# A change to a kernel

A Trainium2 kernel in raw Bass. Each change is traced through the code before it is run; then its result is given, and at the end why.

## The inputs

From the reference program:

~~~python
kernel_name = 'mk_decoder_preln_d2_seqx_r8_a07fb5'
~~~

The reference program's inputs, by name, type and shape:

~~~text
x: float32 [1, 1024, 128]
ctx_768: float32 [1, 6404, 96]
L0_attn_w_q: float32 [128, 128]
L0_attn_w_k: float32 [128, 128]
L0_attn_w_v: float32 [128, 128]
L0_attn_w_o: float32 [128, 128]
L0_xattn_wq: float32 [128, 128]
L0_xattn_bq: float32 [128]
L0_xattn_wk: float32 [96, 128]
L0_xattn_bk: float32 [128]
L0_xattn_wv: float32 [96, 128]
L0_xattn_bv: float32 [128]
L0_xattn_wo: float32 [128, 128]
L0_xattn_bo: float32 [128]
L0_ffn_rw1: float32 [128, 512]
L0_ffn_rb1: float32 [512]
L0_ffn_rw2: float32 [512, 8]
L0_ffn_rb2: float32 [8]
L0_ffn_W1: float32 [8, 128, 512]
L0_ffn_b1: float32 [8, 512]
L0_ffn_W2: float32 [8, 512, 128]
L0_ffn_b2: float32 [8, 128]
L1_attn_Wq: float32 [128, 128]
L1_attn_bq: float32 [128]
L1_attn_Wdown: float32 [128, 32]
L1_attn_bdown: float32 [32]
L1_attn_Wup: float32 [32, 256]
L1_attn_bup: float32 [256]
L1_attn_Wout: float32 [128, 128]
L1_attn_bout: float32 [128]
L1_xattn_w_q: float32 [128, 1024]
L1_xattn_w_kv: float32 [96, 2048]
L1_xattn_w_out: float32 [1024, 128]
L1_xattn_b_out: float32 [128]
L1_ffn_Wg: float32 [128, 8]
L1_ffn_bg: float32 [8]
L1_ffn_W1: float32 [8, 128, 512]
L1_ffn_W2: float32 [8, 512, 128]
L1_ffn_W3: float32 [8, 128, 512]
~~~

## The kernel

This version passes the check below. Parts that the changes do not touch are left out, as marked.

~~~python
from contextlib import ExitStack
import numpy as np
import concourse.bass as bass
from concourse import mybir
from concourse.alu_op_type import AluOpType as ALU
F32, BF16, F32R = mybir.dt.float32, mybir.dt.bfloat16, mybir.dt.float32r
ACT = mybir.ActivationFunctionType
AX = mybir.AxisListType.X
P = 128
T, D = 1024, 128
TT = T // P
HALF = 512
HALVES = T // HALF
HEADS, DH = 16, D // 16
NCTX, DC = 6404, 96
KT = -(-NCTX // P)
NPAD = KT * P
# ... lines 18 to 20 left out
GROUP = 4
GROUPS = HEADS // GROUP
# ... lines 23 to 26 left out
DH2 = 64
FF, FC, EXPERTS = 512, 4, 8
LATENT = 32
class Mem:
# ... lines 31 to 37 left out
    def sb(self, name, shape, dtype=F32):
        return self.stack.enter_context(self.nc.sbuf_tensor(f"{self.prefix}_{name}", shape, dtype))
    def sem(self, name):
        self.sems.append(self.nc.alloc_semaphore(name=f"{self.prefix}_{name}"))
        return self.sems[-1]
def chained(engine, sem):
    count = [0]
# ... lines 45 to 49 left out
def flat(t):
    return t.rearrange("p a b -> p (a b)")
# ... lines 52 to 61 left out
        turned, copied = m.sem("turned"), m.sem("copied")
# ... lines 63 to 98 left out
    RING = 3
# ... lines 100 to 109 left out
        v_filled, v_copied, ones_set = s.sem("v_filled"), s.sem("v_copied"), s.sem("ones_set")
# ... lines 111 to 193 left out
def attend_small_heads(nc, name, PS, ident, kparts, qparts, Vall, Kst, Qst, Vst, O, nkeys, masks, spare=None):
    scale = 1.0 / float(np.sqrt(DH))
    causal = masks is not None
    NT = -(-nkeys // P)
    NCH = -(-nkeys // HALF)
    PIECE = 4
    PIECES = -(-NCH // PIECE)
    UNITS = GROUPS * HALVES
    QT = HALF // P
    RING, PV, SIDE, BANKS = 3, 4, 5, 3
    AHEAD = 4 if causal else 10
# ... lines 205 to 210 left out
        items = []
# ... lines 212 to 221 left out
    STEPS = base[UNITS]
    unit_of = [n for n in range(UNITS) for _ in range(tiles_of(n))]
    maxima = [item for n in range(UNITS) for item in items_of(n)]
    ends = [len([i for i in maxima if i[1] <= n]) for n in range(UNITS)]
    lead = ends[0] + AHEAD
    first = maxima[:ends[0]] + [("t", 0, 0), ("t", 0, 1)] + maxima[ends[0]:lead]
    plan, taken, turned = [], lead, 1
    for j in range(STEPS):
        n = unit_of[j]
        goal = ends[n + 1] + AHEAD if n + 1 < UNITS else len(maxima)
        before = ends[n] + AHEAD
        goal = before + -(-(goal - before) * (j + 1 - base[n]) // tiles_of(n))
        goal = min(len(maxima), goal)
        items = maxima[taken:goal]
# ... lines 236 to 241 left out
        taken = max(taken, goal)
# ... lines 243 to 245 left out
    last_items = [("o", UNITS - 1)]
    order = first + [item for items in plan for item in items] + last_items
    assert [i for i in order if i[0] == "m"] == maxima
    place, freed, n_dve, n_neg = {}, [], 0, 0
    for item in order:
# ... lines 251 to 262 left out
    def bank(p):
        return SIDE + p % BANKS
# ... lines 265 to 267 left out
    with ExitStack() as stack:
        m = Mem(nc, stack, name)
        prob = m.sb("prob", [P, RING, GROUP, HALF])
        top_piece = m.sb("top_piece", [P, 2, 4 * QT, NCH])
        top = m.sb("top", [P, 2, 4 * QT])
# ... lines 273 to 277 left out
        max_scored, dve_freed, top_ready = m.sem("max_scored"), m.sem("dve_freed"), m.sem("top_ready")
        top_turned, negated = m.sem("top_turned"), m.sem("negated")
        scored, exped, pv_done = m.sem("scored"), m.sem("exped"), m.sem("pv_done")
# ... lines 281 to 316 left out
        def _(pe):
            def wait_place(p):
                if p >= BANKS:
                    who, count = freed[p - BANKS]
                    pe.wait_ge(dve_freed if who == "dve" else negated, count)
            def take(item):
                p, n = place[item], item[1]
                g = n // HALVES
                if item[0] == "m":
                    c, a, qt, w = item[2:]
# ... lines 327 to 340 left out
                    for s in range(2):
                        rows = slice(64 * s, 64 * s + 64)
                        i = pe.matmul(PS[:, bank(p + s), 0:w], Qst[rows, g % 2, a, at:at + P],
                                      Kst[rows, g % 2, a, c * HALF:c * HALF + w], start=True, stop=True,
                                      tile_position=(64 * s, 0))
# ... lines 346 to 369 left out
            def score(j, a):
                n, e = unit_of[j], 2 * j + a
                g, kt = n // HALVES, j - base[n]
                if kt == 0 and a == 0:
                    pe.wait_ge(negated, 4 * (n + 1))
                if e >= 2:
                    pe.wait_ge(exped, e - 1)
                first_col = kt * P - n % HALVES * HALF
                masked = causal and first_col >= 0
                for s in range(2):
                    rows = slice(64 * s, 64 * s + 64)
                    i = pe.matmul(PS[:, 2 * (e % 2) + s, :], Kst[rows, g % 2, a, kt * P:(kt + 1) * P],
                                  Qst[rows, g % 2, a, cols(n)], start=True, stop=not masked, tile_position=(64 * s, 0))
                if masked:
                    identb, _, by_key = masks
                    for s in range(2):
                        i = pe.matmul(PS[:, 2 * (e % 2) + s, :], identb[:, :],
                                      by_key[:, HALF - P - first_col:2 * HALF - P - first_col], start=False, stop=True)
                i.then_inc(scored, 1)
            def weigh(j):
                n = unit_of[j]
                kt = j - base[n]
                pe.wait_ge(exped, 2 * (j + 1))
                if kt == 0:
                    if n >= 1:
                        pe.wait_ge(out_copied, n)
                    if n % HALVES == 0:
                        pe.wait_ge(staged, n // HALVES + 1)
                for k in range(GROUP):
                    i = pe.matmul(PS[32 * k:32 * k + 32, PV, :], Vst[:, kt, k, :], prob[:, j % RING, k, :],
                                  start=(kt == 0), stop=(kt == tiles_of(n) - 1), tile_position=(0, 32 * k))
                i.then_inc(pv_done, 1)
            for item in first:
                take(item)
            for j in range(STEPS):
                score(j, 0)
                score(j, 1)
                items = plan[j]
# ... lines 408 to 417 left out
        def _(act):
            def negate(item):
                n, a = item[1], item[2]
                act.wait_ge(top_turned, turn_number[item] + 1)
                for s in range(2):
                    r = 64 * s + ROW
                    act.activation(Qst[r:r + 1, n // HALVES % 2, a, cols(n)], PS[r:r + 1, bank(place[item]), :], ACT.Copy,
                                   scale=-1.0).then_inc(negated, 1)
            def copy_out(n):
                act.wait_ge(pv_done, base[n + 1])
                if n >= 1:
                    act.wait_ge(out_turned, n)
                act.activation(heads_out[:, :], PS[:, PV, :], ACT.Copy).then_inc(out_copied, 1)
# ... lines 431 to 450 left out
        def _(dve):
            def take(item):
                p, n = place[item], item[1]
                if item[0] == "m":
                    c, a, qt, w = item[2:]
# ... lines 456 to 464 left out
                elif item[0] == "o":
# ... lines 466 to 469 left out
                    turned = PS[:, bank(p), :].rearrange("p (t j c) -> p t j c", t=QT, j=GROUP)
# ... lines 471 to 474 left out
                    dve.tensor_tensor(out.rearrange("p t (j d) -> p t j d", d=DH), turned[:, :, :, 0:DH],
                                      inv[:, :, :].unsqueeze(3).to_broadcast([P, QT, GROUP, DH]),
                                      ALU.mult).then_inc(dve_freed, 1)
            dve.memset(top_piece[:, :, :, :], MASKED).then_inc(pieces_set, 1)
# ... lines 479 to 486 left out
def project_out(nc, name, PS, O, x, w, bias_row, ones_row, ident):
    with ExitStack() as stack:
        m = Mem(nc, stack, name)
        OT = m.sb("OT", [P, T])
        turned, copied, summed, added = m.sem("turned"), m.sem("copied"), m.sem("summed"), m.sem("added")
        block = stack.enter_context(nc.Block())
        @block.tensor
        def _(pe):
            for t in range(TT):
                i = pe.transpose(PS[:, t // 4, (t % 4) * P:(t % 4 + 1) * P], O[:, t, :], ident[:, :])
                if t % 4 == 3:
                    i.then_inc(turned, 1)
            pe.wait_ge(copied, 2)
# ... lines 500 to 504 left out
            i.then_inc(summed, 1)
        @block.scalar
        def _(act):
            for b in range(2):
                act.wait_ge(turned, b + 1)
                act.activation(OT[:, b * HALF:(b + 1) * HALF], PS[:, b, :], ACT.Copy).then_inc(copied, 1)
        @block.vector
# ... lines 512 to 520 stand in the diff
        if n < TT:
            return engine.tensor_tensor(buffer.rearrange("p (h g d) -> p h g d", h=HEADS, g=HEADS),
                                        q[:, t, :, :].unsqueeze(2).to_broadcast([P, HEADS, HEADS, DH]),
                                        k[:, t, :, :].unsqueeze(1).to_broadcast([P, HEADS, HEADS, DH]), ALU.mult)
        return engine.tensor_tensor(buffer.rearrange("p (h d g) -> p h d g", h=HEADS, d=DH),
                                    att[:, t, :, :].unsqueeze(2).to_broadcast([P, HEADS, DH, HEADS]),
                                    v[:, t, :, :].rearrange("p g d -> p d g").unsqueeze(1).to_broadcast(
                                        [P, HEADS, DH, HEADS]), ALU.mult)
    with ExitStack() as stack:
        m = Mem(nc, stack, name)
        wq, wdown = m.sb("wq", [P, D]), m.sb("wdown", [P, LATENT])
# ... lines 532 to 534 left out
        raw_q, raw_k = m.sb("raw_q", [P, TT, D]), m.sb("raw_k", [P, TT, HEADS, DH])
        v = m.sb("v", [P, TT, HEADS, DH])
        q, k = m.sb("q", [P, TT, HEADS, DH]), m.sb("k", [P, TT, HEADS, DH])
        t1, t2 = m.sb("t1", [P, TT, HEADS, HQ]), m.sb("t2", [P, TT, HEADS, HQ])
        u1, u2 = m.sb("u1", [P, TT, HEADS, HQ]), m.sb("u2", [P, TT, HEADS, HQ])
# ... lines 540 to 545 stand in the diff
        multiplied, reduced, shifted, exped, divided = (
            m.sem("multiplied"), m.sem("reduced"), m.sem("shifted"), m.sem("exped"), m.sem("divided"))
        block = stack.enter_context(nc.Block())
        @block.sync
        def _(sp):
# ... lines 551 to 556 stand in the diff
            for hf in range(HALVES):
                i = pe.matmul(PS[0:LATENT, hf, :], wdown[:, :], xnT[:, hf * HALF:(hf + 1) * HALF],
                              start=True, stop=True)
            i.then_inc(lat_filled, 1)
            for t in range(TT):
                at = PS[:, 2 + t // 4, (t % 4) * P:(t % 4 + 1) * P]
                pe.matmul(at, xnT[:, t * P:(t + 1) * P], wq[:, :], start=True, stop=False)
                i = pe.matmul(at, ones_row, bq[:, :], start=False, stop=True)
            i.then_inc(filled, 1)
            pe.wait_ge(lat_ready, 1)
            pe.wait_ge(one_set, 1)
            for t in range(TT):
# ... lines 569 to 574 stand in the diff
            act.activation(latent[0:LATENT, :], flat(PS[0:LATENT, 0:2, :]), ACT.Identity,
                           bias=bdown[:, :]).then_inc(lat_ready, 1)
            act.wait_ge(filled, 1)
            act.activation(flat(raw_q[:, :, :]), flat(PS[:, 2:4, :]), ACT.Copy).then_inc(copied, 1)
            act.wait_ge(filled, 2)
# ... lines 580 to 588 stand in the diff
            x1, x2 = src[:, :, :, 0:HQ], src[:, :, :, HQ:DH]
            step(engine.tensor_tensor(a, x1, cos, ALU.mult))
            step(engine.tensor_tensor(b, x2, sin, ALU.mult))
# ... lines 592 to 594 left out
            engine.tensor_tensor(dst[:, :, :, HQ:DH], a, b, ALU.add).then_inc(done, 1)
        @block.gpsimd
        def _(pool):
            pool.memset(latent[LATENT:LATENT + 1, :], 1.0).then_inc(one_set, 1)
            pool.wait_ge(copied, 2)
# ... lines 600 to 610 left out
        def _(dve):
            step = chained(dve, chain)
            dve.wait_ge(copied, 1)
# ... lines 614 to 616 left out
            def reduce(n):
                if n < TT:
                    out, last = att[:, n, :, :].rearrange("p h g -> p (h g)"), DH
                else:
                    out, last = O[:, n - TT, :], HEADS
                if n in of_pool:
                    i = of_pool.index(n)
                    dve.wait_ge(multiplied, i + 1)
                    dve.tensor_reduce(out, prod[:, i % 2, :].rearrange("p (a c) -> p a c", c=last), AX,
                                      ALU.add).then_inc(reduced, 1)
# ... lines 627 to 634 left out
            rows = att[:, :, :, :].rearrange("p t h g -> p (t h) g")
# ... lines 636 to 640 left out
            dve.wait_ge(exped, 1)
            step(dve.tensor_reduce(totr, rows, AX, ALU.add))
            step(dve.reciprocal(totr, totr))
            dve.tensor_tensor(rows, rows, totr.unsqueeze(2).to_broadcast([P, TT * HEADS, HEADS]),
                              ALU.mult).then_inc(divided, 1)
# ... lines 646 to 652 stand in the diff
    MF = -(-NCTX // HALF)
# ... lines 654 to 660 stand in the diff
    maxima = [("m", n, c, qt) for n in range(UNITS) for c in range(MF) for qt in range(QT)]
    PER_UNIT = MF * QT
    first = [("q", 0), ("k", 0, 0), ("q", 1)]
# ... lines 664 to 703 stand in the diff
        if item[0] in ("m", "y"):
# ... lines 705 to 725 stand in the diff
        return slice(f * HALF, min(NPAD, (f + 1) * HALF))
    with ExitStack() as stack:
        m = Mem(nc, stack, name)
# ... lines 729 to 747 stand in the diff
        @block.gpsimd
# ... lines 749 to 766 stand in the diff
                pool.wait_ge(exped, j + 1)
                if kt == 1:
# ... lines 769 to 775 stand in the diff
            def load_in(p):
                cols = slice(p * P, (p + 1) * P)
                sp.dma_start(wk[:, p % 2, :], A["x1_wk"][:, cols]).then_inc(in_loaded[p % 2], 16)
# ... lines 779 to 801 stand in the diff
                if kind in ("m", "y"):
                    wait_place(at + 1)
                if kind == "m":
                    c, qt = item[2:]
                    p = n // HALVES
                    w = min(HALF, NCTX - c * HALF)
                    if qt == 0:
                        if c == 0:
                            pe.wait_ge(hi_copied, hi_count[("q", n)])
                        if n % HALVES == 0:
                            pe.wait_ge(hi_copied, hi_count[("k", p, c)])
                    for s in range(2):
                        ins = pe.matmul(PS[:, bank(at + s), 0:w], q_hi[strip(s), n % QBUFS, qt * P:(qt + 1) * P],
# ... lines 815 to 827 stand in the diff
                        pe.wait_ge(in_loaded[p % 2], 32 * (p // 2 + 1))
                    ins = pe.matmul(PS[:, bank(at), :], wq[:, p % 2, :], xnT[:, hf * HALF:(hf + 1) * HALF],
                                    start=True, stop=True)
                elif kind == "k":
                    p, f = n, item[2]
                    if f == 0:
                        pe.wait_ge(in_loaded[p % 2], 32 * (p // 2 + 1))
# ... lines 835 to 856 stand in the diff
                                            outU[strip(s), n % 2, qt * P:(qt + 1) * P],
                                            wo[strip(s), n // HALVES % 2, :], start=True, stop=True,
                                            tile_position=(s * DH2, 0))
                ins.then_inc(side_filled, 1)
            def score(j):
                n, kt = j // KT, j % KT
                p, hf, b = n // HALVES, n % HALVES, 2 * (j % 2)
# ... lines 864 to 870 stand in the diff
                keys = slice(kt * P, (kt + 1) * P)
                for k, q, start in ((k_hi, q_hi, True), (k_hi, q_lo, False), (k_lo, q_hi, False)):
# ... lines 873 to 909 stand in the diff
            pe.wait_ge(bo_loaded, 16)
            for t in range(TT):
                i = pe.matmul(PS[:, t // 4, (t % 4) * P:(t % 4 + 1) * P], ones_row, bo[:, :], start=True, stop=True)
            i.then_inc(bias_summed, 1)
        @block.scalar
# ... lines 915 to 921 stand in the diff
                    act.activation(q_hi[:, n % QBUFS, :], PS[:, bank(at), :], ACT.Copy).then_inc(hi_copied, 1)
                elif kind == "k":
# ... lines 924 to 955 stand in the diff
                at, kind, n = place[item], item[0], item[1]
                if kind == "m":
                    c, qt = item[2:]
                    w = min(HALF, NCTX - c * HALF)
                    dve.wait_ge(side_filled, filled_count[item])
                    for s in range(2):
                        dve.tensor_reduce(top_piece[:, n % 2, s * QT + qt, c:c + 1], PS[:, bank(at + s), 0:w], AX,
# ... lines 963 to 970 stand in the diff
                                      ALU.subtract).then_inc(dve_freed, 1)
                elif kind == "k":
                    c = chunk(item[2])
                    dve.wait_ge(hi_copied, hi_count[item])
                    dve.tensor_tensor(k_lo[:, n % 2, c], PS[:, bank(at), 0:c.stop - c.start],
                                      k_hi[:, n % 2, c].bitcast(F32), ALU.subtract).then_inc(dve_freed, 1)
                elif kind == "s":
                    dve.wait_ge(side_filled, filled_count[item])
                    if n >= 1:
                        dve.wait_ge(dve_freed, dve_count[("y", n - 1, 1)])
                        dve.wait_ge(added, n * 2 * (QT - 1))
                    dve.reciprocal(inv[:, :], PS[:, bank(at), 0:2 * QT]).then_inc(dve_freed, 1)
                elif kind == "y":
                    dve.wait_ge(side_filled, filled_count[item])
                    dve.wait_ge(dve_freed, dve_count[("s", n)])
                    for s in range(2):
                        if s == 1:
                            dve.wait_ge(dve_freed, dve_count[item + (0,)])
                            dve.wait_ge(added, (n * 2 + 1) * (QT - 1))
                        for j in range(QT):
                            t = n % HALVES * QT + j
                            i = dve.scalar_tensor_tensor(x[:, t, :], PS[:, bank(at + s), j * D:(j + 1) * D],
                                                         inv[:, s * QT + j:s * QT + j + 1], x[:, t, :],
                                                         ALU.mult, ALU.add)
                            i.then_inc(*((added, 1) if j < QT - 1 else (dve_freed, 1)))
            def copy_out(n):
                dve.wait_ge(pv_done, (n + 1) * KT)
                if n >= 2:
                    dve.wait_ge(side_filled, filled_count[("y", n - 2)])
# ... lines 1000 to 1015 stand in the diff
            dve.wait_ge(bias_summed, 1)
            dve.wait_ge(dve_freed, dve_count[last_items[-1] + (1,)])
            dve.wait_ge(added, UNITS * 2 * (QT - 1))
            dve.tensor_tensor(flat(x[:, :, :]), flat(x[:, :, :]), flat(PS[:, 0:2, :]), ALU.add).then_inc(bias_added, 1)
def experts(nc, name, PS, ident, xn, xnT, x, A, ones_row, second):
    W = 3
    with ExitStack() as stack:
# ... lines 1023 to 1037 left out
        order, hot1, hot2, key = (m.sb(n, [P, TT, EXPERTS]) for n in ("order", "hot1", "hot2", "key"))
# ... lines 1039 to 1050 left out
        def _(sp):
            sp.dma_start(bias_g[:, :], A[name + "_bg"]).then_inc(small, 16)
            if second:
                sp.dma_start(wg[:, 0, :], A[name + "_wg"]).then_inc(small, 16)
# ... lines 1055 to 1157 left out
        def _(dve):
# ... lines 1159 to 1185 left out
            with dve.Fori(0, EXPERTS // 2) as i2:
                for u in range(2):
                    e = i2 * 2 + u
                    gate = gates[:, :, bass.ds(e, 1)].to_broadcast([P, TT, D])
                    if second:
                        dve.tensor_tensor(xs[:, :, :], xn[:, :, :], gate, ALU.mult).then_inc(xs_ready, 1)
# ... lines 1192 to 1197 left out
                        dve.tensor_tensor(flat(x[:, :, :]), flat(x[:, :, :]), flat(PS[:, 4:6, :]),
                                          ALU.add).then_inc(y_scaled, 1)
                        dve.wait_ge(y_scaled, e + 1)
                    else:
# ... lines 1202 to 1205 left out
                        dve.tensor_tensor(x[:, :, :], x[:, :, :], scaled[:, :, :], ALU.add).then_inc(y_added, 1)
                        dve.wait_ge(y_added, e + 1)
def decoder(nc, A, out):
    with ExitStack() as stack:
        m = Mem(nc, stack, "k")
        PS = stack.enter_context(nc.psum_tensor("PS", [P, 8, HALF], F32))
        x, xn, xnT = m.sb("x", [P, TT, D]), m.sb("xn", [P, TT, D]), m.sb("xnT", [P, T])
        O = m.sb("O", [P, TT, D])
        ident, identb = m.sb("ident", [P, P]), m.sb("identb", [P, P], BF16)
        ones = m.sb("ones", [1, P])
        ones_row = ones[:, :]
# ... lines 1217 to 1222 stand in the diff
            c = Mem(nc, s_cross, "cross")
            cw, wkv, bq, bo = (c.sb("w", [P, 2, D]), c.sb("wkv", [DC + 1, 2, D]), c.sb("bq", [P, 1]),
                               c.sb("bo", [1, D]))
            Kcross, Qcross = c.sb("Kstack", [P, 2, 2, NPAD], BF16), c.sb("Qstack", [P, 2, 2, T], BF16)
            Vcross = c.sb("Vst", [P, KT, GROUP, 32])
            ctx_loaded, cross_cleared = c.sem("ctx_loaded"), c.sem("cleared")
            def ones_rows(pool, stack_, s, keys, done):
                r = 64 * s + ROW
                return pool.memset(stack_[r:r + 1, :, :, 0:keys], 1.0).then_inc(done, 1)
# ... lines 1232 to 1244 left out
            with ExitStack() as s0:
# ... lines 1246 to 1251 left out
                with ExitStack() as s1:
# ... lines 1253 to 1256 left out
                    def _(sp):
                        sp.dma_start(x[:, :, :], A["x"].rearrange("(t p) d -> p t d", p=P)).then_inc(loaded, 16)
                        sp.dma_start(w[:, :, :], A["self_w"]).then_inc(loaded, 16)
                        for dst, src in ((cw[:, :, :], "x0_w"), (wkv[:, :, :], "x0_wkv"), (bq[:, :], "x0_bq"),
                                         (bo[:, :], "x0_bo")):
                            sp.dma_start(dst, A[src]).then_inc(ctx_loaded, 16)
# ... lines 1263 to 1314 left out
        with ExitStack() as s0:
            a = Mem(nc, s0, "mla")
            wout, bout = a.sb("wout", [P, D]), a.sb("bout", [1, D])
            with ExitStack() as s1:
                b = Mem(nc, s1, "start2")
                loaded = b.sem("loaded")
                block = s1.enter_context(nc.Block())
                @block.sync
                def _(sp):
# ... lines 1324 to 1333 stand in the diff
            b = Mem(nc, s1, "end")
            stored = b.sem("stored")
            block = s1.enter_context(nc.Block())
# ... lines 1337 to 1340 left out
def layouts(i):
    def arr(n):
        return np.asarray(i[n])
    def rows(a, c):
        return a.reshape(c, P, -1).transpose(1, 0, 2)
    z = np.zeros
    ctxT = z((DC + 1, NPAD), np.float32)
# ... lines 1348 to 1374 left out
def kernel(**inputs):
# ... lines 1376 to 1378 left out
    arrays, A = {}, {}
    for name, a in layouts(inputs).items():
        a = np.ascontiguousarray(a)
        arrays[f"in_{name}"] = a
        A[name] = nc.dram_tensor(f"in_{name}", a.shape, mybir.dt.from_np(a.dtype), kind="ExternalInput").ap()
# ... lines 1384 to 1387 left out
~~~

## The check

Each version is built for the chip and then run in the instruction-level simulator with its race detector on. The run must end, and the outputs must be finite and agree with the reference within bounds. A version can fail by a data race, a semaphore race, a deadlock, NaN or inf, wrong values, a read of memory that it has not written, or a refusal by the build. The simulator fills memory that was never written with NaN and refuses most reads of bytes that still belong to an earlier tile.

## Change 1, to the kernel above

~~~diff
--- before.py
+++ after.py
@@ -512,9 +512,12 @@
         def _(dve):
             dve.wait_ge(summed, 1)
             dve.tensor_tensor(flat(x[:, :, :]), flat(x[:, :, :]), flat(PS[:, 2:4, :]), ALU.add).then_inc(added, 1)
-def attend_over_heads(nc, name, PS, xnT, O, A, ones_row):
+def attend_over_heads(nc, name, PS, xnT, O, A, ones_row, ctxT, values):
     HQ = DH // 2
     of_pool = [n for n in range(2 * TT) if n % 3 != 2]
+    VF, STAGES, BEFORE_EXP = -(-KT // 4), 5, 48
+    tiles = [(c, kt) for c in range(2) for kt in range(KT)]
+    pieces = [(c, f) for c in range(2) for f in range(VF)]
     SCORES_OF_POOL = len([n for n in of_pool if n < TT])
     def product(engine, n, buffer, q, k, att, v):
         t = n % TT
@@ -540,6 +543,9 @@
         prod = m.sb("prod", [P, 3, HEADS * HEADS * DH])
         att = m.sb("att", [P, TT, HEADS, HEADS])
         top, total = m.sb("top", [P, TT, HEADS]), m.sb("total", [P, TT, HEADS])
+        wv, stage = m.sb("wv", [DC, HEADS * DH2]), m.sb("stage", [P, STAGES, 4, 4, P])
+        v_loaded, v_filled, v_copied = m.sem("v_loaded"), m.sem("v_filled"), m.sem("v_copied")
+        v_stored = [m.sem(f"v_stored{i}") for i in range(STAGES)]
         loaded, one_set, lat_ready = m.sem("loaded"), m.sem("one_set"), m.sem("lat_ready")
         lat_filled, filled, copied = m.sem("lat_filled"), m.sem("filled"), m.sem("copied")
         chain, pchain, q_ready, k_ready = m.sem("chain"), m.sem("pchain"), m.sem("q_ready"), m.sem("k_ready")
@@ -551,6 +557,16 @@
             for dst, src in ((wq[:, :], A["mla_wq"]), (wdown[:, :], A["mla_wdown"]), (wup[:, :], A["mla_wup"]),
                              (bq[:, :], A["mla_bq"]), (bdown[:, :], A["mla_bdown"]), (trig[:, :, :, :], A["trig"])):
                 sp.dma_start(dst, src).then_inc(loaded, 16)
+            sp.dma_start(wv[:, :], A["x1_wv"]).then_inc(v_loaded, 16)
+            done = 0
+            for i, (c, f) in enumerate(pieces):
+                k = min(4, KT - 4 * f)
+                done += k
+                sp.wait_ge(v_copied, done)
+                sp.dma_start(values[4 * c:4 * c + 4, :, 4 * f:4 * f + k, :].rearrange("q p t d -> p q t d"),
+                             stage[:, i % STAGES, :, 0:k, :]).then_inc(v_stored[i % STAGES], 16)
+            for i in range(STAGES):
+                sp.wait_ge(v_stored[i], 16 * len(pieces[i::STAGES]))
         @block.tensor
         def _(pe):
             pe.wait_ge(loaded, 96)
@@ -569,6 +585,13 @@
                 i = pe.matmul(PS[:, 4 + t // 2, (t % 2) * 2 * D:(t % 2 + 1) * 2 * D], latent[:, t * P:(t + 1) * P],
                               wup[:, :], start=True, stop=True)
             i.then_inc(filled, 1)
+            pe.wait_ge(copied, 3)
+            pe.wait_ge(v_loaded, 16)
+            for i, (c, kt) in enumerate(tiles):
+                if i >= 8:
+                    pe.wait_ge(v_copied, i - 7)
+                pe.matmul(PS[:, i % 8, :], ctxT[0:DC, kt * P:(kt + 1) * P], wv[:, c * HALF:(c + 1) * HALF],
+                          start=True, stop=True).then_inc(v_filled, 1)
         @block.scalar
         def _(act):
             act.wait_ge(lat_filled, 1)
@@ -580,9 +603,21 @@
             kv = PS[:, 4:8, :].rearrange("p b (u h c) -> p (b u) h c", u=2, h=HEADS)
             act.activation(raw_k[:, :, :, :], kv[:, :, :, 0:DH], ACT.Copy).then_inc(copied, 1)
             act.activation(v[:, :, :, :], kv[:, :, :, DH:2 * DH], ACT.Copy).then_inc(copied, 1)
+            def keep(i):
+                c, kt = tiles[i]
+                piece = pieces.index((c, kt // 4))
+                act.wait_ge(v_filled, i + 1)
+                if kt % 4 == 0 and piece >= STAGES:
+                    act.wait_ge(v_stored[piece % STAGES], 16 * (piece // STAGES))
+                act.activation(stage[:, piece % STAGES, :, kt % 4, :],
+                               PS[:, i % 8, :].rearrange("p (q d) -> p q d", q=4), ACT.Copy).then_inc(v_copied, 1)
+            for i in range(BEFORE_EXP):
+                keep(i)
             act.wait_ge(shifted, 1)
             a = att[:, :, :, :].rearrange("p t h g -> p (t h g)")
             act.activation(a, a, ACT.Exp, scale=1.0 / float(np.sqrt(DH))).then_inc(exped, 1)
+            for i in range(BEFORE_EXP, len(tiles)):
+                keep(i)
         def rope(engine, step, dst, src, a, b, done):
             cos = trig[:, 0, :, :].unsqueeze(2).to_broadcast([P, TT, HEADS, HQ])
             sin = trig[:, 1, :, :].unsqueeze(2).to_broadcast([P, TT, HEADS, HQ])
@@ -646,7 +681,7 @@
             dve.wait_ge(divided, 1)
             for n in range(TT, 2 * TT):
                 reduce(n)
-def attend_wide_heads(nc, name, PS, ident, ctxT, xnT, x, O, A, ones_row):
+def attend_wide_heads(nc, name, PS, ident, ctxT, xn, xnT, x, O, A, ones_row, values):
     scale = DH2 ** -0.5
     KF = -(-NPAD // HALF)
     VF = -(-KT // 4)
@@ -654,7 +689,7 @@
     PAIRS = HEADS // 2
     UNITS = PAIRS * HALVES
     QT = HALF // P
-    RING, PV, SIDE, BANKS, QBUFS = 6, 4, 5, 3, 3
+    RING, PV, SIDE, BANKS, QBUFS, VBUFS = 6, 4, 5, 3, 3, 3
     AHEAD = 6
     STEPS = UNITS * KT
     PSf = PS[:, :, :].rearrange("p a b -> p (a b)")
@@ -664,40 +699,34 @@
     for c in range(MF):
         first += [("k", 0, c + 1)] if c + 1 < KF else []
         first += maxima[c * QT:(c + 1) * QT]
-    first += [("v", 0, 0), ("t", 0)] + maxima[PER_UNIT:PER_UNIT + AHEAD]
-    plan, taken, turned = [], PER_UNIT + AHEAD, 1
+    first += [("t", 0)] + maxima[PER_UNIT:PER_UNIT + AHEAD]
+    tiled, whole, taken, turned = [], [], PER_UNIT + AHEAD, 1
     for j in range(STEPS):
         n, kt = j // KT, j % KT
         p = n // HALVES
-        items = []
-        goal = PER_UNIT * (n + 1) + AHEAD + -(-PER_UNIT * (kt + 1) // KT)
-        for item in maxima[taken:goal]:
-            items.append(item)
-        taken = min(len(maxima), max(taken, goal))
-        if n + 1 < UNITS and turned == n + 1 and taken >= PER_UNIT * (n + 2) + 2:
+        if j % 2 == 0:
+            tiled.append([])
+            whole.append([])
+        goal = min(len(maxima), PER_UNIT * (n + 1) + AHEAD + -(-PER_UNIT * (kt + 1) // KT))
+        tiled[-1] += maxima[taken:goal]
+        taken = max(taken, goal)
+        items = whole[-1]
+        if n + 1 < UNITS and turned == n + 1 and (taken >= PER_UNIT * (n + 2) + 2 or kt == KT - 1):
             items.append(("t", n + 1))
             turned += 1
-        elif n + 1 < UNITS and turned == n + 1 and kt == KT - 1:
-            items.append(("t", n + 1))
-            turned += 1
-        if n >= 1 and kt == 7:
+        if n >= 1 and kt == 3:
             items.append(("s", n - 1))
-        if n >= 1 and kt == 9:
+        if n >= 1 and kt == 5:
             items.append(("y", n - 1))
-        if kt % 4 == 2 and kt + 2 < KT:
-            items.append(("v", n, kt // 4 + 1))
-        if kt == KT - 1 and n + 1 < UNITS:
-            items.append(("v", n + 1, 0))
         if kt == 20 and n + 2 < UNITS:
             items.append(("q", n + 2))
         f = (kt - 3) // 6 if n % HALVES == 0 else 8 + (kt - 1) // 6
         if p + 1 < PAIRS and kt == (6 * f + 3 if n % HALVES == 0 else 6 * (f - 8) + 1) and 0 <= f < KF:
             items.append(("k", p + 1, f))
-        plan.append(items)
     last_items = [("s", UNITS - 1), ("y", UNITS - 1)]
-    order = first + [item for items in plan for item in items] + last_items
+    order = first + [item for items in zip(tiled, whole) for part in items for item in part] + last_items
     place, freed = {}, []
-    dve_count, negated_count, value_count = {}, {}, {}
+    dve_count, negated_count = {}, {}
     hi_count = {}
     for item in order:
         place[item] = len(freed)
@@ -705,21 +734,26 @@
             freed += [("dve", len(dve_count) + 1), ("dve", len(dve_count) + 2)]
             dve_count[item + (0,)], dve_count[item + (1,)] = len(dve_count) + 1, len(dve_count) + 2
         elif item[0] == "t":
-            negated_count[item] = 2 * len(negated_count) + 2
+            negated_count[item] = len(negated_count) + 1
             freed.append(("negated", negated_count[item]))
-        elif item[0] == "v":
-            value_count[item] = len(value_count) + 1
-            freed.append(("values", value_count[item]))
         else:
             dve_count[item] = len(dve_count) + 1
             freed.append(("dve", dve_count[item]))
         if item[0] in ("q", "k"):
             hi_count[item] = len(hi_count) + 1
     filled_count = {item: i + 1 for i, item in enumerate(order)}
+    def dve_adds(j):
+        return j % KT % 4 == 3 and 7 <= j % KT
+    sum_count, by_pool, by_dve = [], 0, 0
+    for j in range(STEPS):
+        by_pool, by_dve = by_pool + (not dve_adds(j)), by_dve + dve_adds(j)
+        sum_count.append(by_dve if dve_adds(j) else by_pool)
+    pool_sums = [len([j for j in range((n + 1) * KT) if not dve_adds(j)]) for n in range(UNITS)]
+    dve_sums = [len([j for j in range((n + 1) * KT) if dve_adds(j)]) for n in range(UNITS)]
     def bank(at):
         return SIDE + at % BANKS
     def value_slot(n, f):
-        return (n * VF + f) % 2
+        return (n * VF + f) % VBUFS
     def strip(s):
         return slice(s * DH2, (s + 1) * DH2)
     def chunk(f):
@@ -729,19 +763,22 @@
         k_hi, k_lo = m.sb("k_hi", [P, 2, NPAD], F32R), m.sb("k_lo", [P, 2, NPAD], F32R)
         q_hi, q_lo = m.sb("q_hi", [P, QBUFS, HALF], F32R), m.sb("q_lo", [P, QBUFS, HALF], F32R)
         minus_max, key_ones = m.sb("minus_max", [P, 2, HALF], F32R), m.sb("key_ones", [P, 2, P], F32R)
-        vals = m.sb("vals", [P, 2, 4, P])
-        wk, wq, wv = m.sb("wk", [DC, 2, P]), m.sb("wq", [P, 2, P]), m.sb("wv", [DC, 2, P])
+        vals = m.sb("vals", [P, VBUFS, 4, P])
+        wk, wq = m.sb("wk", [DC, 2, P]), m.sb("wq", [P, 2, P])
         wo, bo, ones_col = m.sb("wo", [P, 2, D]), m.sb("bo", [1, D]), m.sb("ones_col", [P, 1])
         prob, total = m.sb("prob", [P, RING, 2, HALF]), m.sb("total", [P, 2, 2, HALF])
-        top_piece, top = m.sb("top_piece", [P, 2, 2 * QT, MF]), m.sb("top", [P, 2, 2 * QT])
+        top_piece, top = m.sb("top_piece", [P, 2, 2 * QT, MF]), m.sb("top", [P, QT, P])
+        total_dve = flat(xn[:, :, :]).rearrange("p (s q) -> p s q", s=2)
         inv = m.sb("inv", [P, 2 * QT])
         outU = O[:, :, :].rearrange("p (u t) d -> p u (t d)", u=2)
         ones_set, bo_loaded = m.sem("ones_set"), m.sem("bo_loaded")
         in_loaded, out_loaded = ([m.sem("in_loaded0"), m.sem("in_loaded1")],
                                  [m.sem("out_loaded0"), m.sem("out_loaded1")])
         side_filled, hi_copied, dve_freed = m.sem("side_filled"), m.sem("hi_copied"), m.sem("dve_freed")
-        negated, values_copied, top_ready = m.sem("negated"), m.sem("values_copied"), m.sem("top_ready")
-        scored, exped, pv_done, summed = m.sem("scored"), m.sem("exped"), m.sem("pv_done"), m.sem("summed")
+        negated, top_ready = m.sem("negated"), m.sem("top_ready")
+        vals_loaded = [m.sem(f"vals_loaded{i}") for i in range(VBUFS)]
+        scored, exped, pv_done = m.sem("scored"), m.sem("exped"), m.sem("pv_done")
+        summed, dve_summed = m.sem("summed"), m.sem("dve_summed")
         out_copied, added = m.sem("out_copied"), m.sem("added")
         bias_summed, bias_added = m.sem("bias_summed"), m.sem("bias_added")
         block = stack.enter_context(nc.Block())
@@ -749,18 +786,18 @@
         def _(pool):
             pool.memset(key_ones[:, :, :].bitcast(F32), 0.0).then_inc(ones_set, 1)
             pool.wait_ge(ones_set, 1)
-            pool.memset(minus_max[:, :, :].bitcast(F32), 0.0).then_inc(ones_set, 1)
+            pool.memset(top[:, :, :], 0.0).then_inc(ones_set, 1)
             pool.wait_ge(ones_set, 2)
-            for s in range(2):
-                r = slice(s * DH2, s * DH2 + 1)
+            for g in range(4):
+                r = slice(g * 32, g * 32 + 1)
                 pool.memset(key_ones[r, 0, :].bitcast(F32), 1.0).then_inc(ones_set, 1)
-                pool.wait_ge(ones_set, 2 * s + 3)
+                pool.wait_ge(ones_set, 2 * g + 3)
                 pool.memset(key_ones[r, 1, 0:LAST_ROWS].bitcast(F32), 1.0).then_inc(ones_set, 1)
-                pool.wait_ge(ones_set, 2 * s + 4)
+                pool.wait_ge(ones_set, 2 * g + 4)
             pool.memset(ones_col[:, :], 1.0).then_inc(ones_set, 1)
             for j in range(STEPS):
                 n, kt = j // KT, j % KT
-                if kt == 0:
+                if kt == 0 or dve_adds(j):
                     continue
                 rows = P if kt < KT - 1 else LAST_ROWS
                 so_far = total[0:rows, n % 2, :, :]
@@ -769,7 +806,7 @@
                     pool.tensor_tensor(so_far, prob[:, (j - 1) % RING, :, :], prob[:, j % RING, :, :],
                                        ALU.add).then_inc(summed, 2)
                 else:
-                    pool.wait_ge(summed, j)
+                    pool.wait_ge(summed, sum_count[j] - 1)
                     pool.tensor_tensor(so_far, so_far, prob[0:rows, j % RING, :, :], ALU.add).then_inc(summed, 1)
         @block.sync
         def _(sp):
@@ -779,23 +816,31 @@
                 sp.dma_start(wq[:, p % 2, :], A["x1_wq"][:, cols]).then_inc(in_loaded[p % 2], 16)
             def load_out(p):
                 rows = slice(p * P, (p + 1) * P)
-                sp.dma_start(wv[:, p % 2, :], A["x1_wv"][:, rows]).then_inc(out_loaded[p % 2], 16)
                 sp.dma_start(wo[:, p % 2, :], A["x1_wo"][rows, :]).then_inc(out_loaded[p % 2], 16)
             for p in range(2):
                 load_in(p)
                 load_out(p)
             sp.dma_start(bo[:, :], A["x1_bo"]).then_inc(bo_loaded, 16)
-            for p in range(2, PAIRS):
-                sp.wait_ge(scored, (2 * (p - 2) + 1) * KT + 10)
-                load_in(p)
-                sp.wait_ge(scored, (2 * (p - 2) + 2) * KT + 12)
-                load_out(p)
+            for n in range(UNITS):
+                p = n // HALVES + 2
+                for f in range(VF):
+                    i = n * VF + f
+                    if i >= VBUFS:
+                        last = i - VBUFS
+                        sp.wait_ge(pv_done, last // VF * KT + min(KT, 4 * (last % VF) + 4))
+                    k = min(4, KT - 4 * f)
+                    sp.dma_start(vals[:, value_slot(n, f), 0:k, :],
+                                 values[n // HALVES, :, 4 * f:4 * f + k, :]).then_inc(vals_loaded[i % VBUFS], 16)
+                    if f == 5 and n % HALVES == 1 and 1 < p < PAIRS:
+                        load_in(p)
+                    if f == 5 and n % HALVES == 0 and 1 < p - 1 < PAIRS:
+                        load_out(p - 1)
         @block.tensor
         def _(pe):
             def wait_place(at):
                 if at >= BANKS:
                     who, count = freed[at - BANKS]
-                    pe.wait_ge({"dve": dve_freed, "negated": negated, "values": values_copied}[who], count)
+                    pe.wait_ge(dve_freed if who == "dve" else negated, count)
             def side(item):
                 at, kind, n = place[item], item[0], item[1]
                 wait_place(at)
@@ -815,13 +860,9 @@
                                         k_hi[strip(s), p % 2, c * HALF:c * HALF + w], start=True, stop=True,
                                         tile_position=(s * DH2, 0))
                 elif kind == "t":
-                    pe.wait_ge(top_ready, n + 1)
-                    for s in range(2):
-                        r = s * DH2
-                        for qt in range(QT):
-                            ins = pe.matmul(PS[r:r + 1, bank(at), qt * P:(qt + 1) * P],
-                                            top[:, n % 2, s * QT + qt:s * QT + qt + 1], ident[:, :], start=True,
-                                            stop=True, tile_position=(0, r))
+                    pe.wait_ge(top_ready, 2 * (n + 1))
+                    for qt in range(QT):
+                        ins = pe.transpose(PS[:, bank(at), qt * P:(qt + 1) * P], top[:, qt, :], ident[:, :])
                 elif kind == "q":
                     p, hf = n // HALVES, n % HALVES
                     if hf == 0:
@@ -835,22 +876,19 @@
                     c = chunk(f)
                     ins = pe.matmul(PS[:, bank(at), 0:c.stop - c.start], wk[:, p % 2, :], ctxT[0:DC, c],
                                     start=True, stop=True)
-                elif kind == "v":
-                    p, f = n // HALVES, item[2]
-                    if f == 0 and n % HALVES == 0:
-                        pe.wait_ge(out_loaded[p % 2], 32 * (p // 2 + 1))
-                    for t in range(4 * f, min(KT, 4 * f + 4)):
-                        ins = pe.matmul(PS[:, bank(at), t % 4 * P:(t % 4 + 1) * P], ctxT[0:DC, t * P:(t + 1) * P],
-                                        wv[:, p % 2, :], start=True, stop=True)
                 elif kind == "s":
-                    pe.wait_ge(summed, (n + 1) * KT)
+                    pe.wait_ge(summed, pool_sums[n])
+                    pe.wait_ge(dve_summed, dve_sums[n])
                     for s in range(2):
                         for qt in range(QT):
                             k = s * QT + qt
-                            ins = pe.matmul(PS[:, bank(at), k:k + 1], total[:, n % 2, s, qt * P:(qt + 1) * P],
-                                            ones_col[:, :], start=True, stop=True)
+                            pe.matmul(PS[:, bank(at), k:k + 1], total[:, n % 2, s, qt * P:(qt + 1) * P],
+                                      ones_col[:, :], start=True, stop=False)
+                            ins = pe.matmul(PS[:, bank(at), k:k + 1], total_dve[:, s, qt * P:(qt + 1) * P],
+                                            ones_col[:, :], start=False, stop=True)
                 else:
                     pe.wait_ge(out_copied, n + 1)
+                    pe.wait_ge(out_loaded[n // HALVES % 2], 16 * (n // HALVES // 2 + 1))
                     for qt in range(QT):
                         for s in range(2):
                             ins = pe.matmul(PS[:, bank(at + s), qt * D:(qt + 1) * D],
@@ -864,7 +902,6 @@
                 if j >= 2:
                     pe.wait_ge(exped, j - 1)
                 if kt == 0:
-                    pe.wait_ge(negated, negated_count[("t", n)])
                     pe.wait_ge(dve_freed, dve_count[("q", n)])
                 if kt % 4 == 0 and hf == 0:
                     pe.wait_ge(dve_freed, dve_count[("k", p, kt // 4)])
@@ -873,37 +910,46 @@
                     for s in range(2):
                         pe.matmul(PS[:, b + s, :], k[strip(s), p % 2, keys], q[strip(s), n % QBUFS, :],
                                   start=start, stop=False, tile_position=(s * DH2, 0))
-                for s in range(2):
-                    i = pe.matmul(PS[:, b + s, :], key_ones[strip(s), kt // (KT - 1), :], minus_max[strip(s), n % 2, :],
-                                  start=False, stop=True, tile_position=(s * DH2, 0))
-                i.then_inc(scored, 1)
+            def subtract_maxima(j):
+                for b in range(2):
+                    n, kt = (j + b) // KT, (j + b) % KT
+                    if kt == 0:
+                        pe.wait_ge(negated, negated_count[("t", n)])
+                for b in range(2):
+                    n, kt = (j + b) // KT, (j + b) % KT
+                    for s in range(2):
+                        r = 32 * (2 * b + s)
+                        i = pe.matmul(PS[:, 2 * b + s, :], key_ones[r:r + 32, kt // (KT - 1), :],
+                                      minus_max[r:r + 32, n % 2, :], start=False, stop=True, tile_position=(r, 0))
+                    i.then_inc(scored, 1)
             def weigh(j):
                 n, kt = j // KT, j % KT
                 pe.wait_ge(exped, j + 1)
                 if kt == 0 and n >= 1:
                     pe.wait_ge(out_copied, n)
                 if kt % 4 == 0:
-                    pe.wait_ge(values_copied, value_count[("v", n, kt // 4)])
+                    i = n * VF + kt // 4
+                    pe.wait_ge(vals_loaded[i % VBUFS], 16 * (i // VBUFS + 1))
                 for s in range(2):
                     i = pe.matmul(PS[strip(s), PV, :], vals[:, value_slot(n, kt // 4), kt % 4, strip(s)],
                                   prob[:, j % RING, s, :], start=(kt == 0), stop=(kt == KT - 1),
                                   tile_position=(0, s * DH2))
                 i.then_inc(pv_done, 1)
-            pe.wait_ge(ones_set, 7)
+            pe.wait_ge(ones_set, 11)
             for item in first:
                 side(item)
-            for j in range(STEPS):
+            for j in range(0, STEPS, 2):
                 score(j)
-                tiled = [item for item in plan[j] if item[0] == "m"]
-                for item in tiled:
+                score(j + 1)
+                subtract_maxima(j)
+                for item in tiled[j // 2]:
                     side(item)
-                if j % 2 == 1:
-                    if j >= 3:
-                        weigh(j - 2)
+                if j >= 2:
+                    weigh(j - 2)
                     weigh(j - 1)
-                for item in plan[j]:
-                    if item[0] != "m":
-                        side(item)
+                for item in whole[j // 2]:
+                    side(item)
+            weigh(STEPS - 2)
             weigh(STEPS - 1)
             for item in last_items:
                 side(item)
@@ -915,7 +961,7 @@
         def _(act):
             def side(item):
                 at, kind, n = place[item], item[0], item[1]
-                if kind not in ("q", "k", "v", "t"):
+                if kind not in ("q", "k", "t"):
                     return
                 act.wait_ge(side_filled, filled_count[item])
                 if kind == "q":
@@ -924,32 +970,22 @@
                     c = chunk(item[2])
                     act.activation(k_hi[:, n % 2, c], PS[:, bank(at), 0:c.stop - c.start], ACT.Copy
                                    ).then_inc(hi_copied, 1)
-                elif kind == "v":
-                    f = item[2]
-                    k = min(4, KT - 4 * f)
-                    if n >= 1 or f >= 2:
-                        act.wait_ge(pv_done, n * KT + 4 * f - 4 if f >= 2 else
-                                    ((n - 1) * KT + 4 * (VF - 2) + 4 if f == 0 else n * KT))
-                    act.activation(vals[:, value_slot(n, f), 0:k, :].rearrange("p a b -> p (a b)"),
-                                   PS[:, bank(at), 0:k * P], ACT.Copy).then_inc(values_copied, 1)
                 else:
-                    for s in range(2):
-                        r = slice(s * DH2, s * DH2 + 1)
-                        act.activation(minus_max[r, n % 2, :], PS[r, bank(at), :], ACT.Copy, scale=-1.0
-                                       ).then_inc(negated, 1)
-            act.wait_ge(ones_set, 7)
+                    act.activation(minus_max[:, n % 2, :], PS[:, bank(at), :], ACT.Copy, scale=-1.0
+                                   ).then_inc(negated, 1)
             for item in first:
                 side(item)
             for j in range(STEPS):
                 act.wait_ge(scored, j + 1)
                 if j >= RING:
                     act.wait_ge(pv_done, j - RING + 1)
-                    act.wait_ge(summed, j - RING + 1)
+                    act.wait_ge(dve_summed if dve_adds(j - RING) else summed, sum_count[j - RING])
                 b = 2 * (j % 2) * HALF
                 act.activation(prob[:, j % RING, :, :].rearrange("p a b -> p (a b)"), PSf[:, b:b + 2 * HALF], ACT.Exp,
                                scale=scale).then_inc(exped, 1)
-                for item in plan[j]:
-                    side(item)
+                if j % 2 == 1:
+                    for item in whole[j // 2]:
+                        side(item)
         @block.vector
         def _(dve):
             def side(item):
@@ -963,8 +999,12 @@
                                           ALU.max).then_inc(dve_freed, 1)
                     if (c, qt) == (MF - 1, QT - 1):
                         dve.wait_ge(dve_freed, dve_count[item + (1,)])
-                        dve.tensor_reduce(top[:, n % 2, :], top_piece[:, n % 2, :, :], AX, ALU.max
-                                          ).then_inc(top_ready, 1)
+                        if n >= 1:
+                            dve.wait_ge(side_filled, filled_count[("t", n - 1)])
+                        pieces = top_piece[:, n % 2, :, :].rearrange("p (s t) c -> p t s c", s=2)
+                        for g in range(2):
+                            dve.tensor_reduce(top[:, :, g * DH2:(g + 1) * DH2].rearrange("p t (s r) -> p t s r", s=2)
+                                              [:, :, :, 0], pieces, AX, ALU.max).then_inc(top_ready, 1)
                 elif kind == "q":
                     dve.wait_ge(hi_copied, hi_count[item])
                     dve.tensor_tensor(q_lo[:, n % QBUFS, :], PS[:, bank(at), :], q_hi[:, n % QBUFS, :].bitcast(F32),
@@ -1000,16 +1040,27 @@
                 dve.tensor_copy(outU[:, n % 2, :], PS[:, PV, :]).then_inc(out_copied, 1)
             for item in first:
                 side(item)
-            for j in range(STEPS):
+            def add(j):
                 n, kt = j // KT, j % KT
-                if kt == 1 and n >= 1:
-                    copy_out(n - 1)
-                tiled = [item for item in plan[j] if item[0] == "m"]
-                for item in tiled:
+                dve.wait_ge(exped, j + 1)
+                now = prob[:, j % RING, :, :]
+                if kt == 7:
+                    if n >= 1:
+                        dve.wait_ge(side_filled, filled_count[("s", n - 1)])
+                    dve.tensor_copy(total_dve, now).then_inc(dve_summed, 1)
+                else:
+                    dve.wait_ge(dve_summed, sum_count[j] - 1)
+                    dve.tensor_tensor(total_dve, total_dve, now, ALU.add).then_inc(dve_summed, 1)
+            for j in range(0, STEPS, 2):
+                for item in tiled[j // 2]:
                     side(item)
-                for item in plan[j]:
-                    if item[0] != "m":
-                        side(item)
+                for i in (j - 2, j - 1):
+                    if i >= 0 and dve_adds(i):
+                        add(i)
+                    if i >= 0 and i % KT == KT - 1:
+                        copy_out(i // KT)
+                for item in whole[j // 2]:
+                    side(item)
             copy_out(UNITS - 1)
             for item in last_items:
                 side(item)
@@ -1217,6 +1268,7 @@
         ctxT = m.sb("ctxT", [DC + 1, NPAD])
         kparts = nc.dram_tensor("kparts", (PARTS, P, NPAD), BF16, kind="Internal").ap()
         qparts = nc.dram_tensor("qparts", (PARTS, P, T), BF16, kind="Internal").ap()
+        values = nc.dram_tensor("values", (HEADS // 2, P, KT, P), F32, kind="Internal").ap()
         kparts0 = nc.dram_tensor("kparts0", (PARTS, P, T), BF16, kind="Internal").ap()
         qparts0 = nc.dram_tensor("qparts0", (PARTS, P, T), BF16, kind="Internal").ap()
         with ExitStack() as s_cross:
@@ -1324,10 +1376,10 @@
                     sp.dma_start(wout[:, :], A["mla_wout"]).then_inc(loaded, 16)
                     sp.dma_start(bout[:, :], A["mla_bout"]).then_inc(loaded, 16)
                     sp.wait_ge(loaded, 32)
-            attend_over_heads(nc, "mla", PS, xnT, O, A, ones_row)
+            attend_over_heads(nc, "mla", PS, xnT, O, A, ones_row, ctxT, values)
             project_out(nc, "out2", PS, O, x, wout[:, :], bout[:, :], ones_row, ident)
         layernorm(nc, "norm4", x, xn, xnT, ident, PS)
-        attend_wide_heads(nc, "att2", PS, ident, ctxT, xnT, x, O, A, ones_row)
+        attend_wide_heads(nc, "att2", PS, ident, ctxT, xn, xnT, x, O, A, ones_row, values)
         layernorm(nc, "norm5", x, xn, xnT, ident, PS)
         experts(nc, "f1", PS, ident, xn, xnT, x, A, ones_row, True)
         with ExitStack() as s1:
~~~

### Trace

1. The diff in order:
 - `attend_over_heads` gains `ctxT, values`, `tiles`, `pieces` and `BEFORE_EXP`.
 - It adds `wv`, `stage` and the `v_*` semaphores.
 - SP gains a load and 26 stores to DRAM `values`; PE gains 102 matmuls over banks 0-7; ACT gains `keep`.
 - `attend_wide_heads` takes `xn` and `values`; `VBUFS` is 3.
 - The plan becomes `tiled`/`whole`, indexed by step pairs; "v" items go; "t" counts one `negated`.
 - `dve_adds`, `sum_count`, `pool_sums` and `dve_sums` split the running sum; `total_dve` aliases `xn`.
 - `top` becomes [P, QT, P]; Pool memsets change; `ones_set` reaches 11.
 - SP streams `vals`; weight reloads move into that loop.
 - PE transposes `top`, sums two totals, and subtracts maxima per step pair.
 - ACT and DVE follow the pairs.

2. Constants. KT = ceil(6404/128) = 51, NPAD = 6528, MF = 13, VF = 13, QT = 4, HALVES = 2, PAIRS = 8, UNITS = 16. PER_UNIT = 52, `len(maxima)` = 832, STEPS = 816.

3. Does the value projection overwrite banks still being read? `pe.wait_ge(copied, 3)` follows the copies of raw_q, raw_k and v, so banks 2-7 are evacuated; banks 0-1 were read before `lat_ready`. Tile 8 waits `v_copied` 1, and tile 101 waits 94, the copy of tile 93. Each bank is reused only after its reader. Closed.

4. Stage slots. Piece 5 reuses slot 0 after `v_stored[0]` reaches 16; piece 25 waits 80 on slot 0. SP waits `done`, which is 4, 8, ..., 51 for c = 0 and ends at 102. The last piece of each half has k = 3. The closing waits demand 96 on slot 0 and 80 on the others, so `values` is complete before the block ends. ACT's 48 copies before the exp depend only on PE and SP, neither of which needs that exp. Closed.

5. Space in `attend_wide_heads`, bytes per partition.
 - Outer tensors: four of 4096, ident 512, identb 256, ones 512, ctxT 26112, together 43776.
 - k_hi and k_lo 104448; q_hi and q_lo 12288; minus_max 4096; key_ones 1024; vals 6144; wk, wq and wo 3072; bo 512.
 - prob 24576, total 8192, top_piece 832, top 2048, inv 32, ones_col 4.
 - The sum is 211044 before small padding. The Trainium skill's SBUF page gives about 208 KiB usable, 212992 bytes, so it fits with under 2 KiB to spare.

6. Vals ring. Load i = 3 waits `pv_done` for chunk 0, which is 4; load 18 (n = 1, f = 5) waits for chunk 15, 51 + 12 = 63. PE waits `16 * (i // VBUFS + 1)` on that slot's own semaphore, so one load per semaphore is in flight. Reloading wk/wq for pair 2 at that point comes after the q and k items of pair 0, all issued before unit 0 or during `first`. `load_out(2)` at n = 2 waits 114, while ("y", 1) is issued in the pair holding step 107, before weigh(113). Both weight reloads are ordered.

7. Maxima layout. Pool zeroes `top` and sets key_ones rows 0, 32, 64 and 96; counts are 1, 2, 3 to 10, and 11 for ones_col, matching `pe.wait_ge(ones_set, 11)`. DVE writes columns g*64 + s*32 of `top`, so the transpose puts head s on row 32*(2b+s), the row read by `subtract_maxima`. ACT now writes all of `minus_max`, so losing its `ones_set` wait leaves nothing unwritten. DVE reaches `top` only through `side_filled` from PE, after `ones_set` 11.

8. Running sums. At kt = 7, DVE starts `total_dve` after ("s", n-1) is filled; later adds wait their own preceding count. Pool skips the same steps, and "s" waits both totals. kt = 50 gives 50 % 4 = 2, so the short last tile stays with Pool. Closed.

9. KT is odd, so a pair may straddle two units: is "t" always issued before its maximum is needed? PE runs
 `score(j)`, `score(j + 1)`, `subtract_maxima(j)`, then tiled items, weighs, then `for item in whole[j // 2]: side(item)`.
 `subtract_maxima` contains `pe.wait_ge(negated, negated_count[("t", n)])` for a step with kt = 0. Thus ("t", n) must lie in an earlier pair's `whole`.

10. First unit. "t" is added when `taken >= PER_UNIT * (n + 2) + 2 or kt == KT - 1`. For n = 0, taken = 58 + ceil(52(kt+1)/51) must reach 106. At kt = 46 the ceiling is 48, so ("t", 1) enters whole[23], steps 46 and 47. Step 51 is handled in pair (50, 51): early enough.

11. A middle odd unit: n = 1, kt = 46 is j = 97, whole[48]; unit 2 starts at j = 102, pair 51. Early enough too.

12. The last "t". For n = 14 the threshold is 52*16 + 2 = 834. But `goal = min(len(maxima), ...)` and `taken = max(taken, goal)` cap taken at 832. The first condition is never met, and ("t", 15) waits for kt = 50. That step is j = 14*51 + 50 = 764, which is even, so the item goes into whole[382], the pair (764, 765). Step 765 is n = 15, kt = 0.

13. Following pair (764, 765) on PE: both scores are issued, then `subtract_maxima(764)` with b = 1 waits `negated` >= negated_count[("t", 15)] = 16. Only 15 earlier "t" items exist, each giving one increment. The sixteenth comes from ACT's copy of ("t", 15), which waits `side_filled` for that item. That is a PE transpose in whole[382], behind the blocked wait on PE's own queue. ACT moreover stops at `act.wait_ge(scored, 765)`, since the `scored` increments follow the wait. No other engine increments `negated`. The cycle is closed on every schedule.

14. Row tiles. In `subtract_maxima`, row 64 writes bank 2 after rows 0-63 wrote it in score(j+1); the row-0 matmul issued between them needs the same row group as that earlier writer, and PE starts matmuls in order. This is at most a possible concern, against the certain stop in step 13.

15. Ranking: projection, value ring, sums and space hold in the printed lines. The final unit's maximum is scheduled in the same pair that needs it, so the run is expected to stop with PE waiting for `negated` 16.

Verdict before the run: it deadlocks (chance of passing: 4 in 100).

### Result

The version deadlocked.

~~~text
DeadlockException: Deadlock detected!
simulate(): machine quiescent with 13 timeline(s) still parked — deadlock:
  Core 0: PE waits for ACT, ACT waits for PE.
  The program has branches, so an instruction said to be still to come may never run.
  Core 0: PE is stuck at I-33555 (Matmult, kernel.py:922): att2_negated (Sem109) is 15 and must be >= 16. ACT I-37588 (Activation, kernel.py:974) would add 1, but comes 4 instructions after I-37581, where ACT is stuck.
  Core 0: ACT is stuck at I-37581 (EventSemaphore, just before kernel.py:984): att2_scored (Sem114) is 764 and must be >= 765. PE I-33556 (Matmult, kernel.py:922) would add 1, but comes 1 instruction after I-33555, where PE is stuck; 51 more instructions would add to it.
  Core 0: PL is stuck at I-19251 (EventSemaphore, just before kernel.py:810): att2_exped (Sem115) is 764 and must be >= 765. ACT I-37582 (Activation, kernel.py:984) would add 1, but comes 1 instruction after I-37581, where ACT is stuck; 51 more instructions would add to it.
  Core 0: DVE is stuck at I-41347 (EventSemaphore, just before kernel.py:1040): att2_pv_done (Sem116) is 762 and must be >= 765. PE I-33562 (Matmult, kernel.py:934) would 
~~~

## Trying a fix

Steps 12 and 13 found it: the message's `att2_negated` 15 against 16 on PE and `att2_scored` 764 against 765 on ACT are that cycle; the text is cut inside the DVE line. A repair must cap the "t" threshold at `len(maxima)`, as `goal` is capped.

~~~diff
--- before.py
+++ after.py
@@ -712,5 +712,5 @@
         taken = max(taken, goal)
         items = whole[-1]
-        if n + 1 < UNITS and turned == n + 1 and (taken >= PER_UNIT * (n + 2) + 2 or kt == KT - 1):
+        if n + 1 < UNITS and turned == n + 1 and (taken >= min(len(maxima), PER_UNIT * (n + 2) + 2) or kt == KT - 1):
             items.append(("t", n + 1))
             turned += 1
~~~

For n = 14, `taken` is 786 + ceil(52 * 45 / 51) = 832 at kt = 44, so ("t", 15) enters `whole[379]`, steps 758 and 759, right after the last maximum in `tiled[379]`. ACT can negate it before pair (764, 765). Units below 14 keep their thresholds, and no space changes. The remaining risk lies in what has not run yet: unit 15, the final sums, the bias and the numerical comparison. Chance of passing: 88 in 100.

The patched version passed the check.

The run confirms that ("t", 15) now precedes its wait and that unit 15, the final sums and the comparison hold in the simulator; the patched version was not run on a chip. The patch cures the fault and gives up nothing of the change. The arm `kt == KT - 1` no longer fires for any unit and could go. The cap is not the only repair, as "must" above has it: by the same count, `kt == KT - 2` in place of `kt == KT - 1` would put ("t", 15) into `whole[381]`, also before its wait (not run).

## Why change 1 failed

The rule comes from the code: a queue cannot pass a wait for its own later instruction. A chip would hang too (not run); the Trainium skill's page on debugging hangs lists unsatisfiable semaphore waits as a cause.

In the first kernel the late placement was safe: `plan[764]` was issued before `score(765)`, which held the wait on `negated`.

The trace in hindsight. The verdict was right, and steps 12 and 13 decided it. The pass of the patched version settles that the tensors of step 5 fit, as far as building and simulating go. Step 14 stays open for the chip: rows 64 and up write bank 2 after rows 0-63, and bank 1 is likewise written from rows 64-127 and then from row 32, which the step leaves out. The patched version has the same lines, and its simulator pass does not settle that.

To carry over. When a kernel's step loop is regrouped, check for every unit, the last above all, that each side item is issued ahead of the wait on the same queue that needs it, in an earlier group or earlier in the same one. Compare each scheduling threshold with the cap on the counter it tests.
